# A change to a kernel

A Trainium2 kernel in Tile for eight cores. Each change is traced through the code before it is run; then its result is given, and at the end why.

## The reference

~~~python
import numpy as np
import jax
import jax.numpy as jnp
def _softmax(x, axis=-1):
    return jax.nn.softmax(x, axis=axis)
def _gelu(x):
    return jax.nn.gelu(x, approximate=True)
def _silu(x):
    return jax.nn.silu(x)
def _sigmoid(x):
    return jax.nn.sigmoid(x)
def _layernorm(x, axis=-1, eps=1e-05):
    m = jnp.mean(x, axis=axis, keepdims=True)
    v = jnp.var(x, axis=axis, keepdims=True)
    return (x - m) / jnp.sqrt(v + eps)
def _scatter_add(tgt, idx, src, axis=0):
    return tgt.at[idx].add(src)
def _segment_sum(src, seg, n):
    return jax.ops.segment_sum(src, seg, n)
kernel_name = 'mk_prb_d1_jaxref_r4_e54384'
def setup_float32(seed: int=0):
    np.random.seed(seed)
    _w = jnp.asarray
    def _L0_attn_setup():
        import jax, jax.numpy as jnp
        import numpy as np
        NUM_HEADS = 16
        ROPE_BASE = 10000.0
        def _rotate_half(x):
            xr = x.reshape(*x.shape[:-1], -1, 2)
            x1, x2 = (xr[..., 0], xr[..., 1])
            return jnp.stack((-x2, x1), axis=-1).reshape(x.shape)
        def _rope(x):
            hd = x.shape[-1]
            n = x.shape[-2]
            inv_freq = 1.0 / ROPE_BASE ** (jnp.arange(0, hd, 2, dtype=jnp.float32) / hd)
            freqs = jnp.outer(jnp.arange(n, dtype=jnp.float32), inv_freq)
            freqs = jnp.repeat(freqs, 2, axis=-1)
            return x * jnp.cos(freqs) + _rotate_half(x) * jnp.sin(freqs)
        key = jax.random.key(0)
        k0, k1, k2 = jax.random.split(key, 3)
        B, N, D = (2, 512, 256)
        X = jax.random.normal(k0, (B, N, D), jnp.float32)
        Wqkv = jax.random.normal(k1, (D, 3 * D), jnp.float32) * D ** (-0.5)
        Wout = jax.random.normal(k2, (D, D), jnp.float32) * D ** (-0.5)
        bout = jnp.zeros((D,), jnp.float32)
        return {'X': X, 'Wqkv': Wqkv, 'Wout': Wout, 'bout': bout}
    _L0_attn_in = _L0_attn_setup()
    def _L0_ffn_setup():
        import jax, jax.numpy as jnp
        import numpy as np
        NUM_TRUE = 8
        NUM_NULL = 2
        NUM_EXPERTS = NUM_TRUE + NUM_NULL
        TOP_K = 2
        key = jax.random.key(0)
        k0, k1, k2 = jax.random.split(key, 3)
        B, S, D = (4, 512, 256)
        inputs = jax.random.normal(k0, (B, S, D), dtype=jnp.float32)
        gate_w = jax.random.normal(k1, (NUM_EXPERTS, D), dtype=jnp.float32) * 0.02
        gate_b = jnp.zeros((NUM_EXPERTS,), dtype=jnp.float32)
        expert_w = jax.random.normal(k2, (NUM_TRUE, D, D), dtype=jnp.float32) * 0.02
        expert_b = jnp.zeros((NUM_TRUE, D), dtype=jnp.float32)
        return {'inputs': inputs, 'gate_w': gate_w, 'gate_b': gate_b, 'expert_w': expert_w, 'expert_b': expert_b}
    _L0_ffn_in = _L0_ffn_setup()
    _d = {'L0_attn_X': _L0_attn_in['X'], 'L0_attn_Wqkv': _L0_attn_in['Wqkv'], 'L0_attn_Wout': _L0_attn_in['Wout'], 'L0_attn_bout': _L0_attn_in['bout'], 'L0_ffn_gate_w': _L0_ffn_in['gate_w'], 'L0_ffn_gate_b': _L0_ffn_in['gate_b'], 'L0_ffn_expert_w': _L0_ffn_in['expert_w'], 'L0_ffn_expert_b': _L0_ffn_in['expert_b']}
    _x0 = _d['L0_attn_X']
    _d['L0_attn_X'] = jax.random.normal(jax.random.fold_in(jax.random.key(0), 1), (2, 2048, 256), dtype=_x0.dtype)
    del _x0
    return _d
def reference_float32(L0_attn_X, L0_attn_Wqkv, L0_attn_Wout, L0_attn_bout, L0_ffn_gate_w, L0_ffn_gate_b, L0_ffn_expert_w, L0_ffn_expert_b):
    def _L0_attn_ref(X, Wqkv, Wout, bout):
        import jax, jax.numpy as jnp
        import numpy as np
        NUM_HEADS = 16
        ROPE_BASE = 10000.0
        def _rotate_half(x):
            xr = x.reshape(*x.shape[:-1], -1, 2)
            x1, x2 = (xr[..., 0], xr[..., 1])
            return jnp.stack((-x2, x1), axis=-1).reshape(x.shape)
        def _rope(x):
            hd = x.shape[-1]
            n = x.shape[-2]
            inv_freq = 1.0 / ROPE_BASE ** (jnp.arange(0, hd, 2, dtype=jnp.float32) / hd)
            freqs = jnp.outer(jnp.arange(n, dtype=jnp.float32), inv_freq)
            freqs = jnp.repeat(freqs, 2, axis=-1)
            return x * jnp.cos(freqs) + _rotate_half(x) * jnp.sin(freqs)
        B, N, D = X.shape
        H = NUM_HEADS
        hd = D // H
        scale = hd ** (-0.5)
        qkv = X @ Wqkv
        q, k, v = jnp.split(qkv, 3, axis=-1)
        def to_heads(t):
            return t.reshape(B, N, H, hd).transpose(0, 2, 1, 3)
        Q, K, V = (to_heads(q), to_heads(k), to_heads(v))
        Q = _rope(Q)
        K = _rope(K)
        scores = jnp.einsum('bhnd,bhmd->bhnm', Q, K) * scale
        causal = jnp.tril(jnp.ones((N, N), dtype=bool))
        scores = jnp.where(causal, scores, -jnp.inf)
        attn = jax.nn.softmax(scores, axis=-1)
        out = jnp.einsum('bhnm,bhmd->bhnd', attn, V)
        out = out.transpose(0, 2, 1, 3).reshape(B, N, D)
        return out @ Wout + bout
    def _L0_ffn_ref(inputs, gate_w, gate_b, expert_w, expert_b):
        import jax, jax.numpy as jnp
        import numpy as np
        NUM_TRUE = 8
        NUM_NULL = 2
        NUM_EXPERTS = NUM_TRUE + NUM_NULL
        TOP_K = 2
        D = inputs.shape[-1]
        x = inputs.reshape(-1, D)
        gate_logits = x @ gate_w.T + gate_b
        gate_probs = jax.nn.softmax(gate_logits, axis=-1)
        weights, selected = jax.lax.top_k(gate_probs, TOP_K)
        true_mask = selected < NUM_TRUE
        true_weights = weights * true_mask
        denom = true_weights.sum(axis=-1, keepdims=True)
        denom = jnp.where(denom > 0, denom, jnp.ones_like(denom))
        norm_w = (true_weights / denom).astype(x.dtype)
        one_hot = jax.nn.one_hot(selected, NUM_EXPERTS, dtype=norm_w.dtype)
        combine_w = jnp.einsum('tk,tke->te', norm_w, one_hot)[:, :NUM_TRUE]
        expert_out = jnp.einsum('td,edh->teh', x, expert_w) + expert_b[None, :, :]
        out = jnp.einsum('te,teh->th', combine_w, expert_out)
        return out.reshape(inputs.shape[:-1] + (out.shape[-1],))
    x = L0_attn_X
    xn = _layernorm(x, axis=-1)
    x = x + _L0_attn_ref(xn, L0_attn_Wqkv, L0_attn_Wout, L0_attn_bout) + _L0_ffn_ref(xn, L0_ffn_gate_w, L0_ffn_gate_b, L0_ffn_expert_w, L0_ffn_expert_b)
    return x
_drawn_inputs = setup_float32
def setup_float32(seed=0):
    import zlib
    import numpy as np
    out = dict(_drawn_inputs(seed))
    spreads = {'L0_attn_bout': (0.0, 0.1), 'L0_ffn_gate_b': (0.0, 0.1), 'L0_ffn_expert_b': (0.0, 0.1)}
    factors = {}
    for name, (base, spread) in spreads.items():
        noise = np.random.default_rng([zlib.crc32(name.encode()), seed]).standard_normal(out[name].shape)
        drawn = base * np.exp(spread * noise) if base else spread * noise
        out[name] = jnp.asarray(drawn.astype(out[name].dtype))
    for name, factor in factors.items():
        out[name] = (out[name] * factor).astype(out[name].dtype)
    return out
def setup_inputs():
    return {k: jnp.asarray(v).astype(jnp.bfloat16) for k, v in setup_float32(0).items()}
def reference(**inputs):
    out = reference_float32(**{k: v.astype(jnp.float32) for k, v in inputs.items()})
    return jax.tree.map(lambda v: v.astype(jnp.bfloat16), out)
~~~

## The kernel

This version passes the check below.

~~~python
import contextlib
import numpy as np
import ml_dtypes
import concourse.bass as bass
import concourse.tile as tile
from concourse import mybir
F32 = mybir.dt.float32
BF16 = mybir.dt.bfloat16
ALU = mybir.AluOpType
ACTF = mybir.ActivationFunctionType
AX = mybir.AxisListType
N = 2048
D = 256
GROUPS = [list(range(8))]
PIECES = [(0, 512), (512, 512), (1024, 512), (1536, 384), (1920, 128)]
SUBS = [(0, 0, 256), (0, 256, 256), (1, 512, 512), (2, 1024, 512), (3, 1536, 384), (4, 1920, 128)]
def input_shard_spec():
    return {"L0_attn_X": ("core_a", None, None)}
def _tables():
    inv = 1.0 / 10000.0 ** (np.arange(0, 16, 2, dtype=np.float32) / 16)
    fr = np.outer(np.arange(N, dtype=np.float32), inv)
    fr = np.repeat(fr, 2, axis=-1)
    half = np.concatenate([np.cos(fr), np.sin(fr)], axis=1).T
    rope = np.tile(half, (4, 1)).astype(ml_dtypes.bfloat16)
    i = np.arange(128)
    ident = np.eye(128, dtype=np.float32)
    tri = (i[None, :] >= i[:, None]).astype(np.float32)
    fold = ((i[:, None] // 32 == i[None, :] // 32) & (i[:, None] % 16 == i[None, :] % 16)).astype(np.float32)
    ones = np.ones((128, 128), np.float32)
    sel = ((i[:, None] % 32 == 16) & (i[:, None] // 32 == np.arange(4)[None, :])).astype(np.float32)
    consts = np.concatenate([ident, fold, tri, ones, sel], axis=1).astype(ml_dtypes.bfloat16)
    return rope, consts
def _plan():
    lanes = []
    for h in range(4):
        lane, room = [[]], 512
        for si, (pi, q0, qw) in enumerate(SUBS):
            for kb in range((q0 + qw) // 128):
                a = max(q0, 128 * kb)
                while a < q0 + qw:
                    w = min(room, q0 + qw - a)
                    lane[-1].append((pi, h, kb, a, w, 512 - room))
                    a += w
                    room -= w
                    if room == 0:
                        lane.append([])
                        room = 512
            if si == 0:
                lane.append([])
                room = 512
        if not lane[-1]:
            lane.pop()
        lanes.append(lane)
    banks = [lanes[h][r] for r in range(len(lanes[0])) for h in range(4)]
    width = [b[-1][5] + b[-1][4] for b in banks]
    groups, i, odd = [], 0, 0
    while i < len(banks):
        n = 1
        while n < 3 - odd and i + n < len(banks) and width[i + n] == width[i]:
            n += 1
        groups.append((banks[i:i + n], width[i]))
        i += n
        odd ^= 1
    return groups
def kernel(tc: tile.TileContext, ins: dict, outs: list) -> None:
    nc = tc.nc
    ET = mybir.EngineType
    x_d = ins["L0_attn_X"]
    wqkv_d = ins["L0_attn_Wqkv"]
    wout_d = ins["L0_attn_Wout"]
    bout_d = ins["L0_attn_bout"]
    gw_d = ins["L0_ffn_gate_w"]
    gb_d = ins["L0_ffn_gate_b"]
    ew_d = ins["L0_ffn_expert_w"]
    eb_d = ins["L0_ffn_expert_b"]
    out_d = outs[0]
    rope_np, const_np = _tables()
    rope_dd = nc.inline_tensor(rope_np, name="rope_tab")
    const_dd = nc.inline_tensor(const_np, name="const_tab")
    scratch = nc.dram_tensor("c_scratch", [8, 512], BF16)
    st = contextlib.ExitStack()
    with st:
        const = st.enter_context(tc.tile_pool(name="const", bufs=1))
        work = st.enter_context(tc.tile_pool(name="work", bufs=2))
        ppool = st.enter_context(tc.tile_pool(name="ppool", bufs=5))
        ps_s = st.enter_context(tc.psum_pool(name="ps_s", bufs=1))
        ps_o = st.enter_context(tc.psum_pool(name="ps_o", bufs=1))
        ps_m = st.enter_context(tc.psum_pool(name="ps_m", bufs=2))
        st.enter_context(tc.manual_schedule())
        X = const.tile([128, 16, 256], BF16, name="X")
        xv = x_d[0, :, :].rearrange("(n p) d -> p n d", p=128)
        cst = const.tile([128, 516], BF16, name="cst")
        rope = const.tile([128, N], BF16, name="rope")
        wfull = const.tile([128, 2, 3, 4, 64], BF16, name="wfull")
        warm = const.tile([128, 1], F32, name="warm")
        wsrc = const.tile([128, 512], BF16, name="wsrc")
        VA = const.tile([128, 16, 4, 32], BF16, name="VA")
        woutp = const.tile([128, 4, 256], BF16, name="woutp")
        xo = const.tile([128, 4, 256], BF16, name="xo")
        gw = const.tile([10, 256], BF16, name="gw")
        gb = const.tile([128, 10], BF16, name="gb")
        ebias = const.tile([9, 256], BF16, name="ebias")
        ew = const.tile([128, 8, 2, 256], BF16, name="ew")
        nc.vector.memset(wsrc[:], 0.0)
        nc.vector.memset(warm[:], 0.0)
        nc.sync.dma_start(out=X[:, 0:2, :], in_=xv[:, 0:2, :])
        nc.scalar.dma_start(out=cst[:, 0:256], in_=const_dd[:, 0:256])
        nc.sync.dma_start(out=X[:, 2:4, :], in_=xv[:, 2:4, :])
        nc.scalar.dma_start(out=wfull[:].rearrange("p k s g c -> p k (s g c)"), in_=wqkv_d[:, :].rearrange("(k p) n -> p k n", p=128))
        nc.sync.dma_start(out=rope[:, 0:512], in_=rope_dd[:, 0:512])
        nc.sync.dma_start(out=X[:, 4:8, :], in_=xv[:, 4:8, :])
        nc.scalar.activation(out=warm[:], in_=warm[:], func=ACTF.Exp)
        ga = nc.scalar.partition_id() % 4
        nc.sync.dma_start(out=cst[:, 256:516], in_=const_dd[:, 256:516])
        nc.sync.dma_start(out=rope[:, 512:1024], in_=rope_dd[:, 512:1024])
        nc.gpsimd.memset(VA[:], 1.0)
        gpool = nc.gpsimd.partition_id() % 4
        nc.vector.memset(woutp[:], 0.0)
        bdve = nc.vector.partition_id() // 4
        osend = [const.tile([128, 2, 512], BF16, name="osend%d" % c) for c in range(3)]
        for c in range(3):
            nc.vector.memset(osend[c][:], 0.0)
        gs = nc.sync.partition_id() % 4
        nc.sync.dma_start(out=xo[:], in_=x_d[0, :, :].rearrange("(c g p) d -> p c g d", g=4, p=128)[:, :, bass.ds(gs, 1), :].squeeze(2))
        nc.sync.dma_start(out=X[:, 8:12, :], in_=xv[:, 8:12, :])
        nc.sync.dma_start(out=gw[:], in_=gw_d[:, :])
        nc.sync.dma_start(out=gb[:], in_=gb_d[:].partition_broadcast(128))
        nc.sync.dma_start(out=rope[:, 1024:2048], in_=rope_dd[:, 1024:2048])
        nc.sync.dma_start(out=X[:, 12:16, :], in_=xv[:, 12:16, :])
        nc.sync.dma_start(out=ebias[0:8, :], in_=eb_d[:, :])
        nc.sync.dma_start(out=ebias[8:9, :], in_=bout_d[:].rearrange("(o d) -> o d", o=1))
        nc.sync.dma_start(out=ew[:], in_=ew_d[:, :, :].rearrange("e (k p) n -> p e k n", p=128))
        wo_v = wout_d[:, :].rearrange("(g h i) n -> h i g n", g=4, h=4)
        for h in range(4):
            nc.sync.dma_start(out=woutp[32 * h:32 * h + 16, :, :], in_=wo_v[h])
        ident = cst[:, 0:128]
        fold = cst[:, 128:256]
        tri = cst[:, 256:384]
        ones = cst[:, 384:512]
        sel = cst[:, 512:516]
        wps = ps_o.tile([128, 512], F32, name="OT")
        def dummy(n):
            for _ in range(n):
                nc.tensor.matmul(wps[:], lhsT=wsrc[:, 0:128], rhs=wsrc[:], start=True, stop=True)
        dummy(14)
        wqk = const.tile([128, 2, 8, 2, 8, 2], BF16, name="wqk")
        wv = const.tile([128, 2, 64], BF16, name="wv")
        def wslice(s, g):
            return wfull[:, :, s, bass.ds(g, 1), :].squeeze(2)
        def wprep_act(s, g):
            r = wslice(s, g)
            nc.scalar.copy(out=wqk[:, :, 4 * s:4 * s + 4, 0].rearrange("p k h i t -> p k h (i t)"), in_=r.rearrange("p k (h i) -> p k h i", h=4))
            rt = r.rearrange("p k (h i t) -> p k h i t", h=4, t=2)
            nc.scalar.mul(out=wqk[:, :, 4 * s:4 * s + 4, 1, :, 0], in_=rt[:, :, :, :, 1], mul=-1.0)
            nc.scalar.copy(out=wqk[:, :, 4 * s:4 * s + 4, 1, :, 1], in_=rt[:, :, :, :, 0])
        wqk_f = wqk[:].rearrange("p k a b c d -> p k (a b c d)")
        XT = const.tile([128, 2, N], BF16, name="XT")
        QK = const.tile([128, 2, N], BF16, name="QK")
        KT = const.tile([128, N], BF16, name="KT")
        QT = QK[:, 0, :]
        stats = const.tile([128, 16, 6], F32, name="stats")
        mv = const.tile([128, 16, 2], F32, name="mv")
        rstd = const.tile([128, 16], F32, name="rstd")
        nmr = const.tile([128, 16], F32, name="nmr")
        ve = const.tile([128, 16], F32, name="ve")
        mhalf = const.tile([128, 4], F32, name="mhalf")
        nc.vector.memset(mhalf[:], -0.5)
        def rows(i):
            return X[:, i, :]
        def ln_stats(i0, n):
            for i in range(i0, i0 + n):
                nc.vector.bn_stats(out=stats[:, i, :], in_=rows(i))
            for i in range(i0, i0 + n):
                nc.vector.bn_aggr(out=mv[:, i, :], in_=stats[:, i, :])
        def ln_rstd(i0, n):
            nc.vector.tensor_scalar(out=ve[:, i0:i0 + n], in0=mv[:, i0:i0 + n, 1], scalar1=1e-5, scalar2=None, op0=ALU.add)
            nc.gpsimd.tensor_tensor(out=rstd[:, i0:i0 + n], in0=ve[:, i0:i0 + n], in1=mhalf[:, 0:n], op=ALU.pow)
        def ln_dve(i, dst):
            nc.vector.tensor_scalar(out=dst, in0=rows(i), scalar1=mv[:, i, 0:1], scalar2=rstd[:, i:i + 1], op0=ALU.subtract, op1=ALU.mult)
        def ln_pool(i0, n, dst):
            nc.gpsimd.tensor_tensor(out=nmr[:, i0:i0 + n], in0=mv[:, i0:i0 + n, 0], in1=rstd[:, i0:i0 + n], op=ALU.mult)
            nc.gpsimd.tensor_scalar(out=nmr[:, i0:i0 + n], in0=nmr[:, i0:i0 + n], scalar1=-1.0, scalar2=None, op0=ALU.mult)
            for i in range(i0, i0 + n):
                nc.gpsimd.tensor_scalar(out=dst[:, i - i0, :], in0=rows(i), scalar1=rstd[:, i:i + 1], scalar2=nmr[:, i:i + 1], op0=ALU.mult, op1=ALU.add)
        def transposes(src, n):
            tp = ps_m.tile([128, 2, 128 * n], BF16, name="misc")
            for j in range(n):
                for k in range(2):
                    nc.tensor.transpose(tp[:, k, 128 * j:128 * j + 128], src[:, j, 128 * k:128 * k + 128], ident)
            return tp
        def proj(dst, s, t0, tw):
            for k in range(2):
                nc.tensor.matmul(dst, lhsT=wqk_f[:, k, 128 * s:128 * s + 128], rhs=XT[:, k, t0:t0 + tw], start=(k == 0), stop=(k == 1))
        def vproj(n0, n):
            vp = ps_m.tile([128, n, 64], F32, name="misc")
            for j in range(n):
                for k in range(2):
                    nc.tensor.matmul(vp[:, j, :], lhsT=XT[:, k, 128 * (n0 + j):128 * (n0 + j) + 128], rhs=wv[:, k, :], start=(k == 0), stop=(k == 1))
            return vp
        def vcopy(vp, n0, n):
            nc.vector.tensor_copy(out=VA[:, n0:n0 + n, :, 0:16], in_=vp[:].rearrange("p j (h i) -> p j h i", h=4))
        def ropemul(s, ps, t0, tw):
            nc.vector.tensor_tensor(out=QK[:, s, t0:t0 + tw], in0=ps, in1=rope[:, t0:t0 + tw], op=ALU.mult)
        def stats_gen(n0, xn):
            ln_stats(n0, 2)
            yield 0.95, 0, 1
            ln_stats(n0 + 2, 2)
            ln_rstd(n0, 4)
            ln_pool(n0, 4, xn)
            yield 1.0, 0, 1
        def chunk_gen(t0, xn):
            n0, tw = t0 // 128, 512
            for hf in range(2):
                tp = transposes(xn[:, 2 * hf:2 * hf + 2, :], 2)
                nc.vector.tensor_copy(out=XT[:, :, t0 + 256 * hf:t0 + 256 * hf + 256], in_=tp[:])
                yield 0.35, 0.25, 1
            pk = ps_m.tile([128, tw], F32, name="misc")
            proj(pk[:], 1, t0, tw)
            ropemul(1, pk[:], t0, tw)
            yield 0.6, 0.5, 1
            pf = ps_m.tile([128, tw], F32, name="misc")
            nc.tensor.matmul(pf[:], lhsT=fold, rhs=QK[:, 1, t0:t0 + tw], start=True, stop=True)
            nc.vector.tensor_copy(out=KT[:, t0:t0 + tw], in_=pf[:])
            yield 0.6, 0.25, 1
            pq = ps_m.tile([128, tw], F32, name="misc")
            proj(pq[:], 0, t0, tw)
            ropemul(0, pq[:], t0, tw)
            yield 0.6, 0.5, 1
            vp = vproj(n0, 4)
            vcopy(vp, n0, 4)
            yield 0.35, 0.3, 1
        def half_gen(n0, xn):
            t0 = 128 * n0
            if xn is not None:
                norm2(n0, xn)
                xt_act(xn, t0)
                yield 0.5, 0.4, 1
            pk = ps_m.tile([128, 256], F32, name="misc")
            proj(pk[:], 1, t0, 256)
            ropemul(1, pk[:], t0, 256)
            pq = ps_m.tile([128, 256], F32, name="misc")
            proj(pq[:], 0, t0, 256)
            ropemul(0, pq[:], t0, 256)
            yield 0.7, 0.5, 1
            pf = ps_m.tile([128, 256], F32, name="misc")
            nc.tensor.matmul(pf[:], lhsT=fold, rhs=QK[:, 1, t0:t0 + 256], start=True, stop=True)
            nc.scalar.copy(out=KT[:, t0:t0 + 256], in_=pf[:])
            vp = vproj(n0, 2)
            vcopy(vp, n0, 2)
            yield 0.2, 0.4, 1
        every = {pi: const.tile([128, 8, PIECES[pi][1]], BF16, name="every%d" % pi) for pi in (3, 4)}
        orecv = [const.tile([128, 8, 128], BF16, name="orecv%d" % c) for c in range(3)]
        y_all = [const.tile([128, 8, 256], BF16, name="y_all%d" % c) for c in range(3)]
        f_last = const.tile([128, 8, 256], BF16, name="f_last")
        f_mine = const.tile([128, 4, 256], BF16, name="f_mine")
        turn = [0]
        def next_stream():
            turn[0] += 1
            return "s%d" % (turn[0] % 3)
        def gather(dst, src):
            with tc.collective(replica_groups=GROUPS, shared_outs=[dst], sems=1, stream=next_stream()) as cc:
                (recv,) = cc.sems
                cc.remote_dma_broadcast_einops(dst, src, remote_sem=recv, repeat="R p f -> S p R f")
                cc.wait_inc(recv, 16, acquire=[dst])
        def exchange(dst, src):
            with tc.collective(replica_groups=GROUPS, shared_outs=[dst], sems=1, stream=next_stream()) as cc:
                (recv,) = cc.sems
                cc.remote_dma_broadcast_einops(dst, src, remote_sem=recv, rearrange="R p S f -> S p R f")
                cc.wait_inc(recv, 16, acquire=[dst])
        def finish_gen(pi, osb):
            q0, qw = PIECES[pi]
            nt = qw // 128
            lt = ps_m.tile([128, nt, 4], F32, name="misc")
            for j in range(nt):
                nc.tensor.matmul(lt[:, j, :], lhsT=osb[:, 128 * j:128 * j + 128], rhs=sel, start=True, stop=True)
            rl = work.tile([128, 4, 4, 1], F32, name="rl")
            nc.vector.reciprocal(out=rl[:, 0:nt, :, 0], in_=lt[:])
            rx = work.tile([128, 4, 4, 32], BF16, name="rx")
            nc.vector.tensor_copy(out=rx[:, 0:nt], in_=rl[:, 0:nt].to_broadcast([128, nt, 4, 32]))
            yield 0.6, 0.2, 1
            rb = ps_m.tile([128, 512], F32, name="misc")
            for j in range(nt):
                nc.tensor.matmul(rb[:, 128 * j:128 * j + 128], lhsT=rx[:, j].rearrange("p h i -> p (h i)"), rhs=ident, start=True, stop=True)
            if pi < 3:
                nc.vector.tensor_tensor(out=osend[pi][:, bass.ds(bdve, 1), :].squeeze(1), in0=osb[:], in1=rb[:], op=ALU.mult)
                exchange(orecv[pi][:], osend[pi][:].rearrange("p b (g f) -> p (b g) f", g=4))
            else:
                otn = work.tile([128, 512], BF16, name="otn")
                nc.vector.tensor_tensor(out=otn[:, 0:qw], in0=osb[:, 0:qw], in1=rb[:, 0:qw], op=ALU.mult)
                gather(every[pi][:], otn[:, 0:qw])
            yield 0.6, 0.2, 1
        def own_gen(c):
            while not f_done[0]:
                yield 0, 0, 1
            w = ps_m.tile([128, 256], F32, name="misc")
            for r in range(8):
                nc.tensor.matmul(w[:], lhsT=orecv[c][:, r, :], rhs=woutp[:, r % 4, :], start=(r == 0), stop=(r == 7))
            y = work.tile([128, 256], BF16, name="y_own")
            nc.vector.tensor_tensor(out=y[:], in0=w[:], in1=f_mine[:, c, :], op=ALU.add)
            gather(y_all[c][:], y[:])
            for b in range(2):
                nc.sync.dma_start(out=out_d[b, 512 * c:512 * c + 512, :].rearrange("(g p) d -> p g d", p=128), in_=y_all[c][:, 4 * b:4 * b + 4, :])
            yield 0.35, 0.9, 1
        def out_tile(pi, j, y, w):
            q0, qw = PIECES[pi]
            jc = (q0 + 128 * j) // 128 % 4
            for b in range(2):
                for gg in range(4):
                    nc.tensor.matmul(w[:, b, :], lhsT=every[pi][:, 4 * b + gg, 128 * j:128 * j + 128], rhs=woutp[:, gg, :], start=(gg == 0), stop=(gg == 3))
            nc.vector.tensor_tensor(out=y[:, j], in0=w, in1=f_last[:, jc:jc + 5:4, :], op=ALU.add)
            nc.sync.dma_start(out=out_d[:, q0 + 128 * j:q0 + 128 * j + 128, :].rearrange("b p d -> p b d"), in_=y[:, j])
        def out_gen(pi):
            nt = PIECES[pi][1] // 128
            y = work.tile([128, nt, 2, 256], BF16, name="y%d" % nt)
            for j in range(nt):
                w = ps_m.tile([128, 2, 256], F32, name="misc")
                out_tile(pi, j, y, w[:])
                yield 0.6, 0.9, 1
        def ffn_gen():
            mvo = const.tile([128, 4, 2], F32, name="mvo")
            rso = const.tile([128, 4], F32, name="rso")
            nc.gpsimd.tensor_copy(out=mvo[:], in_=mv[:].rearrange("p (c g) s -> p c g s", g=4)[:, :, bass.ds(gpool, 1), :].squeeze(2))
            nc.gpsimd.tensor_copy(out=rso[:], in_=rstd[:].rearrange("p (c g) -> p c g", g=4)[:, :, bass.ds(gpool, 1)].squeeze(2))
            xnT = const.tile([128, 2, 512], BF16, name="xnT")
            xrT = const.tile([128, 2, 512], BF16, name="xrT")
            tp = transposes(xo, 4)
            nc.vector.tensor_copy(out=xrT[:], in_=tp[:])
            yield 0.6, 0.5, 1
            gp = ps_m.tile([128, 2, 10], BF16, name="misc")
            for k in range(2):
                nc.tensor.transpose(gp[:, k, :], gw[:, 128 * k:128 * k + 128], ident[0:10, 0:10])
            gwT = const.tile([128, 2, 10], BF16, name="gwT")
            nc.vector.tensor_copy(out=gwT[:], in_=gp[:])
            yield 0.1, 0.1, 1
            lp = ps_m.tile([128, 5, 10], F32, name="misc")
            for j in range(4):
                for k in range(2):
                    nc.tensor.matmul(lp[:, j, :], lhsT=xrT[:, k, 128 * j:128 * j + 128], rhs=gwT[:, k, :], start=(k == 0), stop=(k == 1))
            for k in range(2):
                nc.tensor.matmul(lp[:, 4, :], lhsT=ones, rhs=gwT[:, k, :], start=(k == 0), stop=(k == 1))
            lraw = const.tile([128, 5, 10], F32, name="lraw")
            nc.vector.tensor_copy(out=lraw[:], in_=lp[:])
            lg = const.tile([128, 4, 10], F32, name="lg")
            lm = const.tile([128, 4, 10], F32, name="lm")
            top = const.tile([128, 4, 8], F32, name="top")
            rep = const.tile([128, 4, 10], F32, name="rep")
            pool = nc.gpsimd
            pool.tensor_tensor(out=lm[:], in0=lraw[:, 4:5, :].to_broadcast([128, 4, 10]), in1=mvo[:, :, 0:1].to_broadcast([128, 4, 10]), op=ALU.mult)
            pool.tensor_tensor(out=lm[:], in0=lraw[:, 0:4, :], in1=lm[:], op=ALU.subtract)
            pool.tensor_tensor(out=lm[:], in0=lm[:], in1=rso[:].unsqueeze(2).to_broadcast([128, 4, 10]), op=ALU.mult)
            pool.tensor_tensor(out=lg[:], in0=lm[:], in1=gb[:].unsqueeze(1).to_broadcast([128, 4, 10]), op=ALU.add)
            yield 0.1, 0.4, 2
            for j in range(4):
                nc.vector.max(out=top[:, j, :], in_=lg[:, j, :])
            pe = const.tile([128, 4, 10], F32, name="pe")
            pool.tensor_tensor(out=pe[:], in0=lg[:], in1=top[:, :, 0:1].to_broadcast([128, 4, 10]), op=ALU.subtract)
            pool.memset(top[:, :, 2:8], 3.0e38)
            yield 0.4, 0, 2
            for j in range(4):
                nc.vector.match_replace(out=rep[:, j, :], in_to_replace=top[:, j, :], in_values=lg[:, j, :], imm_value=-3.0e38)
            nc.vector.tensor_tensor(out=rep[:], in0=rep[:], in1=lg[:], op=ALU.not_equal)
            nc.scalar.activation(out=pe[:], in_=pe[:], func=ACTF.Exp)
            pool.tensor_tensor(out=pe[:], in0=pe[:], in1=rep[:], op=ALU.mult)
            yield 0.5, 0, 2
            den = const.tile([128, 4, 1], F32, name="den")
            dz = const.tile([128, 4, 1], F32, name="dz")
            nc.vector.reduce_sum(out=den[:], in_=pe[:, :, 0:8], axis=AX.X)
            nc.vector.scalar_tensor_tensor(out=dz[:], in0=den[:], scalar=0.0, in1=den[:], op0=ALU.is_equal, op1=ALU.add)
            nc.vector.reciprocal(out=dz[:], in_=dz[:])
            cw = const.tile([128, 4, 8], BF16, name="cw")
            pool.tensor_tensor(out=cw[:], in0=pe[:, :, 0:8], in1=dz[:].to_broadcast([128, 4, 8]), op=ALU.mult)
            cT = const.tile([9, 512], BF16, name="cT")
            pool.memset(cT[:], 1.0)
            yield 0.5, 0, 2
            cp = ps_m.tile([8, 512], BF16, name="misc")
            for j in range(4):
                nc.tensor.transpose(cp[:, 128 * j:128 * j + 128], cw[:, j, :], ident)
            nc.vector.tensor_copy(out=cT[0:8, :], in_=cp[:])
            nc.sync.dma_start(out=scratch[:, :], in_=cT[0:8, :])
            cb = const.tile([128, 8, 512], BF16, name="cb")
            for e in range(0, 8, 4):
                nc.sync.dma_start(out=cb[:, e:e + 4], in_=scratch[e:e + 4, :].partition_broadcast(128))
            yield 0.35, 0.3, 4
            while not done_chunks[0]:
                yield 0, 0, 1
            for k in range(2):
                nc.sync.dma_start(out=xnT[:, k, :].rearrange("p (c t) -> p c t", c=4), in_=XT[:, k, :].rearrange("p (c g t) -> p c g t", c=4, g=4)[:, :, bass.ds(gs, 1), :].squeeze(2))
            yield 0, 0, 3
            xs = const.tile([128, 8, 2, 512], BF16, name="xs")
            def scale(j, e0, eng):
                t = slice(128 * j, 128 * j + 128)
                eng.tensor_tensor(out=xs[:, e0:e0 + 4, :, t], in0=xnT[:, :, t].unsqueeze(1).to_broadcast([128, 4, 2, 128]), in1=cb[:, e0:e0 + 4, t].unsqueeze(2).to_broadcast([128, 4, 2, 128]), op=ALU.mult)
            scale(2, 4, pool)
            scale(3, 4, pool)
            scale(0, 0, nc.vector)
            yield 0.6, 0, 1
            for j in range(4):
                fp = ps_m.tile([128, 256], F32, name="misc")
                nc.tensor.matmul(fp[:], lhsT=cT[:, 128 * j:128 * j + 128], rhs=ebias[:], start=True, stop=False)
                for e in range(8):
                    for k in range(2):
                        nc.tensor.matmul(fp[:], lhsT=xs[:, e, k, 128 * j:128 * j + 128], rhs=ew[:, e, k, :], start=False, stop=(e == 7 and k == 1))
                    if e == 1 and j < 2:
                        scale(j, 4, nc.vector)
                    if e == 5 and j < 3:
                        scale(j + 1, 0, nc.vector)
                    yield 0.6 * (e == 1 and j < 2 or e == 5 and j < 3), 0.27, 0
                nc.vector.tensor_tensor(out=f_mine[:, j, :], in0=fp[:], in1=xo[:, j, :], op=ALU.add)
                yield 0.35, 0.0, 1
            gather(f_last[:], f_mine[:, 3, :])
            f_done[0] = True
            yield 0, 0, 1
        groups = _plan()
        units = []
        total = {}
        for gi, (banks, w) in enumerate(groups):
            for bi, bank in enumerate(banks):
                for si, u in enumerate(bank):
                    units.append((u[0], gi, si, bi, u))
                    total[u[0:2]] = total.get(u[0:2], 0) + 1
        units.sort(key=lambda t: t[0:4])
        row_of, row_end = {}, []
        flat = [(gi, u) for gi, (banks, w) in enumerate(groups) for bank in banks for u in [bank]]
        for i, (gi, bank) in enumerate(flat):
            for u in bank:
                row_of[u] = i // 4
            if i % 4 == 3:
                row_end.append(gi)
        si_row = row_of.get
        left = {pi: sum(1 for t in units if t[0] == pi) for pi in range(len(PIECES))}
        done = {}
        S_t, P_t = {}, {}
        def fill(g):
            banks, width = groups[g]
            S = ps_s.tile([128, 3 - g % 2, 512], F32, name="S%d" % (g % 2))
            for si in range(max(len(b) for b in banks)):
                for bi, bank in enumerate(banks):
                    if si >= len(bank):
                        continue
                    (pi, h, kb, a, w, off) = bank[si]
                    nc.tensor.matmul(S[:, bi, off:off + w], lhsT=KT[32 * h:32 * h + 32, 128 * kb:128 * kb + 128], rhs=QT[32 * h:32 * h + 32, a:a + w], start=True, stop=True)
            S_t[g] = S
        def expo(g):
            banks, width = groups[g]
            P = ppool.tile([128, 3 - g % 2, 512], BF16, name="P%d" % (g % 2))
            nb = len(banks)
            nc.scalar.activation(out=P[:, 0:nb, 0:width], in_=S_t.pop(g)[:, 0:nb, 0:width], func=ACTF.Exp, scale=0.25)
            P_t[g] = P
        def mask(g):
            banks, width = groups[g]
            P = P_t[g]
            diag = [[off for (pi, h, kb, a, w, off) in bank if a == 128 * kb] for bank in banks]
            bi, nb, cost = 0, len(banks), 0.0
            while bi < nb:
                e = bi + 1
                while e < nb and diag[e] == diag[bi]:
                    e += 1
                for o in diag[bi]:
                    v = P[:, bi:e, o:o + 128]
                    nc.vector.tensor_tensor(out=v, in0=v, in1=tri.unsqueeze(1).to_broadcast([128, e - bi, 128]), op=ALU.mult)
                    cost += 0.06 + 0.07 * (e - bi)
                bi = e
            return cost
        cur = {"pi": 0, "OT": None, "pos": 0}
        def pv(g):
            lanes = [[], [], [], []]
            while cur["pos"] < len(units):
                pi, gi, si, bi, u = units[cur["pos"]]
                if row_end[si_row(u)] > g or pi != cur["pi"]:
                    break
                lanes[u[1]].append(units[cur["pos"]])
                cur["pos"] += 1
            batch = [lane[i] for i in range(max(map(len, lanes))) for lane in lanes if i < len(lane)]
            for pi, gi, si, bi, u in batch:
                if cur["OT"] is None:
                    cur["OT"] = ps_o.tile([128, 512], F32, name="OT")
                (_, h, kb, a, w, off) = u
                c0 = a - PIECES[pi][0]
                seen = done.get((pi, h), 0)
                nc.tensor.matmul(cur["OT"][32 * h:32 * h + 32, c0:c0 + w], lhsT=VA[:, kb, h, :], rhs=P_t[gi][:, bi, off:off + w], start=(seen == 0), stop=(seen + 1 == total[pi, h]), tile_position=(0, 32 * h), skip_group_check=True)
                done[pi, h] = seen + 1
                left[pi] -= 1
            pi = cur["pi"]
            if pi < len(PIECES) and left[pi] == 0:
                qw = PIECES[pi][1]
                osb = work.tile([128, 512], BF16, name="osb")
                nc.vector.tensor_copy(out=osb[:, 0:qw], in_=cur["OT"][:, 0:qw])
                cur["pi"] += 1
                cur["OT"] = None
                return pi, osb
            return None
        wprep_act(1, ga)
        wprep_act(0, ga)
        nc.scalar.copy(out=wv[:], in_=wslice(2, ga))
        xnA, xnB, xnC, xnD = [work.tile([128, 2, 256], BF16, name="xn" + c) for c in "ABCD"]
        def norm2(i0, xn):
            for j in range(2):
                ln_dve(i0 + j, xn[:, j, :])
        def xt_act(xn, t0):
            tp = transposes(xn, 2)
            nc.scalar.copy(out=XT[:, :, t0:t0 + 256], in_=tp[:])
        ln_stats(0, 2)
        ln_rstd(0, 2)
        ln_stats(2, 2)
        ln_rstd(2, 2)
        norm2(0, xnA)
        xt_act(xnA, 0)
        norm2(2, xnB)
        xt_act(xnB, 256)
        SA = ps_s.tile([128, 3, 512], F32, name="S0")
        SQ = ps_s.tile([128, 2, 512], F32, name="S1")
        proj(SA[:, 0, 0:256], 1, 0, 256)
        proj(SQ[:, 0, 0:256], 0, 0, 256)
        ln_stats(4, 2)
        ln_rstd(4, 2)
        ropemul(1, SA[:, 0, 0:256], 0, 256)
        ropemul(0, SQ[:, 0, 0:256], 0, 256)
        dummy(2)
        nc.tensor.matmul(SA[:, 1, 0:256], lhsT=fold, rhs=QK[:, 1, 0:256], start=True, stop=True)
        nc.scalar.copy(out=KT[:, 0:256], in_=SA[:, 1, 0:256])
        KB = ps_m.tile([128, 256], F32, name="misc")
        proj(KB[:], 1, 256, 256)
        proj(SQ[:, 1, 0:256], 0, 256, 256)
        norm2(4, xnC)
        ropemul(1, KB[:], 256, 256)
        ropemul(0, SQ[:, 1, 0:256], 256, 256)
        fill(0)
        expo(0)
        xt_act(xnC, 512)
        FB = ps_m.tile([128, 256], F32, name="misc")
        nc.tensor.matmul(FB[:], lhsT=fold, rhs=QK[:, 1, 256:512], start=True, stop=True)
        nc.scalar.copy(out=KT[:, 256:512], in_=FB[:])
        ln_stats(6, 2)
        ln_rstd(6, 2)
        vpA = vproj(0, 4)
        fill(1)
        vcopy(vpA, 0, 4)
        c1a, c1b = half_gen(4, None), half_gen(6, xnD)
        active = []
        done_chunks, f_done = [False], [False]
        def add(gen, slot, wait=0):
            active.append([gen, slot + wait])
        def zip_gen(a, b):
            for r in a:
                yield r
                yield next(b)
            yield from b
        xn2 = work.tile([128, 4, 256], BF16, name="xn2")
        xn3 = work.tile([128, 4, 256], BF16, name="xn3")
        c2 = chunk_gen(1024, xn2)
        c3 = chunk_gen(1536, xn3)
        ffn = ffn_gen()
        c1 = zip_gen(c1a, c1b)
        need = {1: c1, 2: c2, 3: c3}
        add(c1, 0)
        add(stats_gen(8, xn2), 0)
        add(c2, 4)
        add(stats_gen(12, xn3), 2)
        add(ffn, 5)
        add(c3, 9)
        def force(gen):
            for _ in gen:
                pass
            active[:] = [a for a in active if a[0] is not gen]
            if gen is c3:
                done_chunks[0] = True
        G = len(groups)
        dve = pe_t = last_slot = 0.0
        held = False
        for g in range(G + 1):
            if g + 1 < G and g >= 1:
                for c in {u[3] // 512 for bank in groups[g + 1][0] for u in bank}:
                    if c in need:
                        force(need.pop(c))
                fill(g + 1)
            if 1 <= g < G:
                expo(g)
            slot = 0.05 + 0.427 * (len(groups[g][0]) if g < G else 1)
            dve = max(0.0, dve - last_slot) + (mask(g - 1) if g >= 1 else 0.0)
            pe_t = max(0.0, pe_t - last_slot) + 0.4
            last_slot = slot
            f = None
            if g >= G - 4 or g % 2 == 0 or held:
                before = cur["pos"]
                f = pv(g - 2 if g < G - 1 else g - 1)
                pe_t += (0.11 + 0.06 * (cur["pos"] - before)) if cur["pos"] > before else 0.0
                held = f is not None
            if f is not None:
                if f[0] < 3:
                    add(finish_gen(*f), g + 1)
                    add(own_gen(f[0]), g + 9)
                else:
                    active.insert(0, [finish_gen(*f), g + 1])
                dve += 0.6
            switched = False
            for item in list(active):
                while item[1] <= g and dve < slot + 0.2 and pe_t < slot + 0.15:
                    try:
                        d, p, wait = next(item[0])
                        dve += d
                        pe_t += p + 0.11 * (p > 0 and not switched)
                        switched = switched or p > 0
                        item[1] = g + wait
                    except StopIteration:
                        active.remove(item)
                        if item[0] is c3:
                            done_chunks[0] = True
                        break
        while active:
            force(active[0][0])
        while cur["pi"] < len(PIECES):
            f = pv(G)
            force(finish_gen(*f))
        for pi in (3, 4):
            force(out_gen(pi))
~~~

## The check

Each version is built for the chip and then run in the instruction-level simulator with its race detector on. The run must end, and the outputs must be finite and agree with the reference within bounds. A version can fail by a data race, a semaphore race, a deadlock, NaN or inf, wrong values, a read of memory that it has not written, or a refusal by the build. The simulator fills memory that was never written with NaN and refuses most reads of bytes that still belong to an earlier tile. Tile gives a tile its slot at its first write; tiles of one tag take their slots in the order in which the code first writes them, while other ready work may be reordered; a deadlock over slots is found when the kernel is built.

## Change 1, to the kernel above

~~~diff
--- before.py
+++ after.py
@@ -33,21 +33,21 @@
 def _plan():
     lanes = []
     for h in range(4):
-        lane, room = [[]], 512
+        lane = [[]]
+        full = room = 384
         for si, (pi, q0, qw) in enumerate(SUBS):
             for kb in range((q0 + qw) // 128):
                 a = max(q0, 128 * kb)
                 while a < q0 + qw:
                     w = min(room, q0 + qw - a)
-                    lane[-1].append((pi, h, kb, a, w, 512 - room))
+                    lane[-1].append((pi, h, kb, a, w, full - room))
                     a += w
                     room -= w
                     if room == 0:
                         lane.append([])
-                        room = 512
-            if si == 0:
-                lane.append([])
-                room = 512
+                        room = full
+            if si < 2:
+                full = room = (448, 512)[si]
         if not lane[-1]:
             lane.pop()
         lanes.append(lane)
@@ -229,25 +229,6 @@
             vp = vproj(n0, 4)
             vcopy(vp, n0, 4)
             yield 0.35, 0.3, 1
-        def half_gen(n0, xn):
-            t0 = 128 * n0
-            if xn is not None:
-                norm2(n0, xn)
-                xt_act(xn, t0)
-                yield 0.5, 0.4, 1
-            pk = ps_m.tile([128, 256], F32, name="misc")
-            proj(pk[:], 1, t0, 256)
-            ropemul(1, pk[:], t0, 256)
-            pq = ps_m.tile([128, 256], F32, name="misc")
-            proj(pq[:], 0, t0, 256)
-            ropemul(0, pq[:], t0, 256)
-            yield 0.7, 0.5, 1
-            pf = ps_m.tile([128, 256], F32, name="misc")
-            nc.tensor.matmul(pf[:], lhsT=fold, rhs=QK[:, 1, t0:t0 + 256], start=True, stop=True)
-            nc.scalar.copy(out=KT[:, t0:t0 + 256], in_=pf[:])
-            vp = vproj(n0, 2)
-            vcopy(vp, n0, 2)
-            yield 0.2, 0.4, 1
         every = {pi: const.tile([128, 8, PIECES[pi][1]], BF16, name="every%d" % pi) for pi in (3, 4)}
         orecv = [const.tile([128, 8, 128], BF16, name="orecv%d" % c) for c in range(3)]
         y_all = [const.tile([128, 8, 256], BF16, name="y_all%d" % c) for c in range(3)]
@@ -526,16 +507,42 @@
         ropemul(0, SQ[:, 1, 0:256], 256, 256)
         fill(0)
         expo(0)
-        xt_act(xnC, 512)
         FB = ps_m.tile([128, 256], F32, name="misc")
         nc.tensor.matmul(FB[:], lhsT=fold, rhs=QK[:, 1, 256:512], start=True, stop=True)
         nc.scalar.copy(out=KT[:, 256:512], in_=FB[:])
+        fill(1)
+        expo(1)
+        xt_act(xnC, 512)
         ln_stats(6, 2)
         ln_rstd(6, 2)
-        vpA = vproj(0, 4)
-        fill(1)
-        vcopy(vpA, 0, 4)
-        c1a, c1b = half_gen(4, None), half_gen(6, xnD)
+        dummy(2)
+        fill(2)
+        def kq(t0):
+            for s_ in (1, 0):
+                p = ps_m.tile([128, 256], F32, name="misc")
+                proj(p[:], s_, t0, 256)
+                ropemul(s_, p[:], t0, 256)
+        def fold_act(t0):
+            p = ps_m.tile([128, 256], F32, name="misc")
+            nc.tensor.matmul(p[:], lhsT=fold, rhs=QK[:, 1, t0:t0 + 256], start=True, stop=True)
+            nc.scalar.copy(out=KT[:, t0:t0 + 256], in_=p[:])
+        kq(512)
+        norm2(6, xnD)
+        expo(2)
+        dummy(1)
+        fold_act(512)
+        xt_act(xnD, 768)
+        fill(3)
+        expo(3)
+        dummy(1)
+        kq(768)
+        mask(0)
+        vcopy(vproj(0, 4), 0, 4)
+        fold_act(768)
+        mask(1)
+        fill(4)
+        vcopy(vproj(4, 4), 4, 4)
+        mask(2)
         active = []
         done_chunks, f_done = [False], [False]
         def add(gen, slot, wait=0):
@@ -550,9 +557,7 @@
         c2 = chunk_gen(1024, xn2)
         c3 = chunk_gen(1536, xn3)
         ffn = ffn_gen()
-        c1 = zip_gen(c1a, c1b)
-        need = {1: c1, 2: c2, 3: c3}
-        add(c1, 0)
+        need = {2: c2, 3: c3}
         add(stats_gen(8, xn2), 0)
         add(c2, 4)
         add(stats_gen(12, xn3), 2)
@@ -567,16 +572,16 @@
         G = len(groups)
         dve = pe_t = last_slot = 0.0
         held = False
-        for g in range(G + 1):
-            if g + 1 < G and g >= 1:
+        for g in range(4, G + 1):
+            if g + 1 < G:
                 for c in {u[3] // 512 for bank in groups[g + 1][0] for u in bank}:
                     if c in need:
                         force(need.pop(c))
                 fill(g + 1)
-            if 1 <= g < G:
+            if g < G:
                 expo(g)
             slot = 0.05 + 0.427 * (len(groups[g][0]) if g < G else 1)
-            dve = max(0.0, dve - last_slot) + (mask(g - 1) if g >= 1 else 0.0)
+            dve = max(0.0, dve - last_slot) + mask(g - 1)
             pe_t = max(0.0, pe_t - last_slot) + 0.4
             last_slot = slot
             f = None
~~~

### Trace

1. Hunks in order.
   - `_plan`: the bank fill limit becomes 384 for the first SUBS entry, 448 for the second and 512 after. This alters units, offsets, widths, groups and `row_end`.
   - `half_gen` is removed.
   - Prologue: `fill(1)`…`fill(4)`, `expo(1)`…`expo(3)`, `mask(0)`…`mask(2)`, new helpers `kq` and `fold_act`, both `vproj`/`vcopy` pairs and extra `dummy` calls. Tags touched: S0, S1, P0, P1, "misc", OT.
   - `c1` leaves `need` and `active`.
   - The main loop starts at g=4 instead of 0, and its `g >= 1` guards are dropped.

2. `_plan`, by hand for one lane.
   - si=0: kb0 (a=0, w=256, off 0), kb1 (a=128, w=128, off 256). Room reaches 0, so a fresh list opens, and full becomes 448.
   - si=1: kb0 (256, w 256, off 0), kb1 (256, w 192, off 256), bank full at 448. Next bank: kb1 (448, w 64, off 0), kb2 (256, w 256, off 64), kb3 (384, w 128, off 320), full at 448. Then full becomes 512.
   - Does `full` change in the middle of a bank, spoiling `full - room`? Both changes fall on an empty bank, so offsets stay contiguous and every column under `0:width` is written before `expo` reads it.
   - From si=2 on there are 3328+5376+5376+2048 = 16128 columns, which is 31 full rows and one row of 256.

3. Groups. Banks 0-3 have width 384, 4-11 have 448, 12-135 have 512 and 136-139 have 256.
   - g0 = banks 0,1,2; g1 = bank 3; g2 = 4,5,6; g3 = 7,8; g4 = 9,10,11; g5 = 12,13; g6 = 14,15,16; … g54 = 134,135; g55 = 136,137; g56 = 138,139. G = 57.
   - Even groups hold at most three banks and odd groups at most two, which fits `3 - g % 2`.
   - `row_end` begins 1, 3, 4, 6.

4. Masks. In g3, bank 7 (row 1) has no unit with `a == 128 * kb`, so its list is empty. Bank 8 (row 2) has offsets [64, 320]. The lists differ, so bank 8 is masked alone, at a cost of 2 × 0.13 = 0.26. The 64-wide piece has a=448 with kb=1 and is no diagonal. Every diagonal piece has w ≥ 128.

5. Does each `fill` in the prologue find its operands?
   - `fill(1)` is row 0, h=3, and of the keys needs only `KT[:, 0:256]`, copied from SA.
   - `fill(2)` needs keys 0:256 and queries 256:512, which are roped before it.
   - `fill(3)` and `fill(4)` reach kb3, which the FB copy into `KT[:, 256:512]` has written.
   - `fill(5)`, at the first trip, needs queries 512:1024. `kq(512)` follows `xt_act(xnC, 512)`, and `kq(768)` follows `xt_act(xnD, 768)`. `norm2(6, xnD)` follows `ln_rstd(6, 2)`. These close.

6. Slots of S, misc and OT.
   - S0 goes SA, g0, g2, g4. `expo(0)` stands before `fill(2)` and `expo(2)` before `fill(4)`.
   - S1 goes SQ, g1, g3. `ropemul(0, SQ[:, 1, ...])` stands before `fill(1)` and `expo(1)` before `fill(3)`. `expo(3)` stands before `fill(5)`.
   - Each new "misc" tile is read on the line after its matmuls, so two slots suffice with no cycle.
   - The new dummies write `wps` (tag OT) before the first `pv` creates its own OT tile. No slot cycle appears.

7. PSUM rows. Does a bank receive two row tiles at once? Each S bank holds one head, so concurrent row tiles go to different banks, as the Trainium skill (PSUM page) demands. In `pv` the four heads are column tiles with disjoint partitions of one bank, which that page permits. The first start per (pi, h) clears its own quadrant's bits, so the later columns 256:512 overwrite first.

8. The moved loop start meets the slot numbers in `active`, which were not moved: `add(stats_gen(8, xn2), 0)`, `add(c2, 4)`, `add(stats_gen(12, xn3), 2)`, `add(ffn, 5)`, `add(c3, 9)`. Formerly trips g=0 to 3 came before slot 4, giving the statistics generator room to finish. Now the first trip is g=4. Can `c2` advance before `xn2` is written?

9. Trip g=4 by hand.
   - `fill(5)`, then `expo(4)`. g4 has three banks, so slot = 0.05 + 0.427·3 = 1.331.
   - dve = 0 + `mask(3)` = 0.26. pe_t = 0.4.
   - g is even, so `pv(2)` runs. Row 0 (`row_end` 1) yields two units in each of four lanes, 8 in all. The next unit is in row 1, whose end 3 > 2 breaks the loop. pe_t += 0.11 + 0.48, giving 0.99. `left[0]` is not 0, so f is None.
   - Limits: dve < 1.531, pe_t < 1.481.
   - First item, `stats_gen(8, xn2)`: `ln_stats(n0, 2)` then `yield 0.95, 0, 1`. dve = 1.21 and its slot becomes 5, so its while loop stops. `ln_pool(n0, 4, xn)` has not been reached.
   - Second item, c2: slot 4 <= 4, 1.21 < 1.531, 0.99 < 1.481. `next` runs `tp = transposes(xn[:, 2 * hf:2 * hf + 2, :], 2)` with xn = xn2, hf = 0.

10. Who has written `xn2` by then? It is created by `xn2 = work.tile([128, 4, 256], BF16, name="xn2")`. Its only writer is the `nc.gpsimd.tensor_scalar(out=dst[:, i - i0, :], ...)` in `ln_pool`, called from the second part of `stats_gen`, at g=5 at the earliest. So the four transposes of the first half are issued ahead of every write of xn2. Dependency tracking follows code order, so the later write is a write after read and cannot repair it. `need` does not help either: `force(need.pop(2))` drives only c2, not its statistics.

11. Could the budget arithmetic be off enough to save it? c2 would have to see dve ≥ 1.531 or pe_t ≥ 1.481. The margins are 0.32 and 0.49, and every term is counted above. After c2's first yield dve is 1.56, so `stats_gen(12, xn3)` gets no turn in this trip. c3 at slot 9 is a lesser matter.

12. Weighing. Plan, slots, masks and operands hold. The transposes of `xn2` at g=4 read a tile with no earlier write, on every schedule, since the generator order is fixed when the kernel is built. The tile has not even a slot at that point, so the forecast is a refused read of unwritten memory. NaN spreading into XT would be the same fault seen later, and a builder refusal is the less likely form.

Verdict before the run: it reads memory that it has not written, or goes out of bounds (chance of passing: 4 in 100).

### Result

The version produced NaN or inf.

~~~text
concourse.bass_interp.WorkerFailure: Worker process crashed during simulation: 1 (exit code 1), 2 (exit code 1), 3 (exit code 1), 4 (exit code 1), 5 (exit code 1), 6 (exit code 1), 7 (exit code 1), 8 (exit code 1)
Worker 1 raised bass_rust.NonfiniteError: misc_406 has 65536 nan elements, 100%
(The other workers' errors are in this exception's `raised`, and on stderr.)
~~~

## Trying a fix

Steps 9 and 10 found it: `misc_406`, 65536 elements, all nan, has the size of the `[128, 2, 256]` tile from `transposes` of `xn2`. A repair must keep `c2` behind its statistics; restoring its four-trip lead moves only slot 4 to 8.

~~~diff
--- before.py
+++ after.py
@@ -560,5 +560,5 @@
         need = {2: c2, 3: c3}
         add(stats_gen(8, xn2), 0)
-        add(c2, 4)
+        add(c2, 8)
         add(stats_gen(12, xn3), 2)
         add(ffn, 5)
~~~

At g=4 both statistics generators take their first part. Trips 5 and 6 exceed the dve and pe_t limits; trip 7 runs both second parts, writing `xn2` and `xn3`. `c2` starts at 8, `c3` at 9, and `ffn` stands behind the statistics in `active`. `force` of `c2` comes only at g=13, before `fill(14)`. The remaining risk is a fault hidden in the new prologue or in the later order of collectives and slots; none was found. Chance of passing: 88 in 100.

The patched version passed the check.

The pass confirms that slot 8 puts the transposes of `xn2` behind its writes; the patched version was not run on a chip. The patch cures the fault and gives up only turns of `c2` before trip 8. The order still rests on slots and budgets, as does that of `ffn`, whose slot 5 trails `stats_gen(12, xn3)`. In the forecast, "`c3` starts at 9" is false: at trip 9 dve is 1.165 against 1.104 when `c3` is reached.

## Why change 1 failed

The rule comes from the check's description: memory never written is filled with NaN, so a tile's writer must come before its reader in the code's order. Before the change, trips 0 to 3 let the statistics finish ahead of slot 4.

On a chip (not run) the transposes would likewise be issued before the writes of `xn2`, so XT columns 1024:1280, and K, Q and V from them, would be built from leftover SBUF bytes.

The trace in hindsight. Steps 9 and 10 decided it and hold, with the recounted budgets 1.21, 0.99, 1.531 and 1.481. The expected form of failure was not right.

Step 12 is false in "the forecast is a refused read of unwritten memory": the read went through and NaN was reported. Its "has not even a slot at that point" rests on the check's rule that a tile gets its slot at its first write, but neither the build nor the simulator refused the read.

Step 11's "c3 at slot 9 is a lesser matter" stays open for the failing version, which did not run past this fault. The patched version keeps slot 9 for `c3` and passes; there `xn3` is written at trip 7.

To carry over. When a change moves the start of a loop that schedules generators by slot number, replay its trips from the first until each consumer takes its first turn, and check that every producer generator reaches its write before its consumer's read, since slot gaps may have been the only ordering.
